# Output path reworked: the accumulator rows become the kernel's output, and the on-chip final transpose and last-tile merge are removed

A Trainium2 kernel in raw Bass, reviewed for correctness before it was run.

## The reference

~~~python
import numpy as np
import jax
import jax.numpy as jnp
def _softmax(x, axis=-1):
    return jax.nn.softmax(x, axis=axis)
def _gelu(x):
    return jax.nn.gelu(x, approximate=True)
def _silu(x):
    return jax.nn.silu(x)
def _sigmoid(x):
    return jax.nn.sigmoid(x)
def _layernorm(x, axis=-1, eps=1e-05):
    m = jnp.mean(x, axis=axis, keepdims=True)
    v = jnp.var(x, axis=axis, keepdims=True)
    return (x - m) / jnp.sqrt(v + eps)
def _scatter_add(tgt, idx, src, axis=0):
    return tgt.at[idx].add(src)
def _segment_sum(src, seg, n):
    return jax.ops.segment_sum(src, seg, n)
kernel_name = 'mk_metaformer_d1_conv_nchw2048_r4_f9501d'
def setup_inputs(seed: int=0):
    np.random.seed(seed)
    _w = jnp.asarray
    def _rec_inputs():
        import jax
        import jax.numpy as jnp
        _gk = jax.random.key(seed)
        x = -0.0003929 + 0.9999 * jax.random.normal(jax.random.fold_in(_gk, 1), (4, 512, 16, 32), jnp.float32)
        return x
    x = _rec_inputs()
    def _L0_conv_setup():
        import jax, jax.numpy as jnp
        import numpy as np
        B, L, H, D = (4, 512, 16, 32)
        KERNEL_SIZES = (3, 7, 15)
        C = H * D
        def _causal_dwconv(x_flat, w):
            k = w.shape[-1]
            return jax.lax.conv_general_dilated(x_flat, w, window_strides=(1,), padding=[(k - 1, 0)], dimension_numbers=('NCH', 'OIH', 'NCH'), feature_group_count=x_flat.shape[1])
        key = jax.random.key(seed)
        k0, k1, k2, k3, k4 = jax.random.split(key, 5)
        x = jax.random.normal(k0, (B, L, H, D), dtype=jnp.float32)
        w3 = jax.random.normal(k1, (C, 1, 3), dtype=jnp.float32) * 0.02
        w7 = jax.random.normal(k2, (C, 1, 7), dtype=jnp.float32) * 0.02
        w15 = jax.random.normal(k3, (C, 1, 15), dtype=jnp.float32) * 0.02
        bound = 1.0 / np.sqrt(3 * D)
        w_mix = jax.random.uniform(k4, (D, 3 * D), dtype=jnp.float32, minval=-bound, maxval=bound)
        return {'x': x, 'w3': w3, 'w7': w7, 'w15': w15, 'w_mix': w_mix}
    _L0_conv_all = _L0_conv_setup()
    _L0_conv_in = {k: v for k, v in _L0_conv_all.items() if k in ('w3', 'w7', 'w15', 'w_mix')}
    del _L0_conv_all
    def _L0_ffn_setup():
        import jax, jax.numpy as jnp
        import numpy as np
        NUM_EXPERTS = 8
        TOP_K = 2
        FFN_DIM = 512
        HIDDEN_DIM = 1024
        key = jax.random.key(seed)
        k0, k1, k2, k3, k4 = jax.random.split(key, 5)
        scale = 0.02
        return {'hidden_states': jax.random.normal(k0, (2, 256, FFN_DIM), dtype=jnp.float32), 'gate_w': jax.random.normal(k1, (NUM_EXPERTS, FFN_DIM), dtype=jnp.float32) * scale, 'w1': jax.random.normal(k2, (NUM_EXPERTS, FFN_DIM, HIDDEN_DIM), dtype=jnp.float32) * scale, 'w2': jax.random.normal(k3, (NUM_EXPERTS, HIDDEN_DIM, FFN_DIM), dtype=jnp.float32) * scale, 'w3': jax.random.normal(k4, (NUM_EXPERTS, FFN_DIM, HIDDEN_DIM), dtype=jnp.float32) * scale}
    _L0_ffn_all = _L0_ffn_setup()
    _L0_ffn_in = {k: v for k, v in _L0_ffn_all.items() if k in ('gate_w', 'w1', 'w2', 'w3')}
    del _L0_ffn_all
    return {'x': x, 'L0_conv_w3': _L0_conv_in['w3'], 'L0_conv_w7': _L0_conv_in['w7'], 'L0_conv_w15': _L0_conv_in['w15'], 'L0_conv_w_mix': _L0_conv_in['w_mix'], 'L0_ffn_gate_w': _L0_ffn_in['gate_w'], 'L0_ffn_w1': _L0_ffn_in['w1'], 'L0_ffn_w2': _L0_ffn_in['w2'], 'L0_ffn_w3': _L0_ffn_in['w3']}
def reference(x, L0_conv_w3, L0_conv_w7, L0_conv_w15, L0_conv_w_mix, L0_ffn_gate_w, L0_ffn_w1, L0_ffn_w2, L0_ffn_w3):
    import jax
    import jax.numpy as jnp
    def _L0_conv_ref(x, w3, w7, w15, w_mix):
        import jax, jax.numpy as jnp
        import numpy as np
        B, L, H, D = (4, 512, 16, 32)
        KERNEL_SIZES = (3, 7, 15)
        C = H * D
        def _causal_dwconv(x_flat, w):
            k = w.shape[-1]
            return jax.lax.conv_general_dilated(x_flat, w, window_strides=(1,), padding=[(k - 1, 0)], dimension_numbers=('NCH', 'OIH', 'NCH'), feature_group_count=x_flat.shape[1])
        b, l, h, d = x.shape
        n_scales = 3
        x_flat = x.reshape(b, l, h * d).transpose(0, 2, 1)
        outs = [_causal_dwconv(x_flat, w) for w in (w3, w7, w15)]
        y = jnp.concatenate(outs, axis=1)
        y = y.reshape(b, h, n_scales * d, l).transpose(0, 3, 1, 2)
        return jnp.einsum('blhm,dm->blhd', y, w_mix)
    def _L0_ffn_ref(hidden_states, gate_w, w1, w2, w3):
        import jax, jax.numpy as jnp
        import numpy as np
        NUM_EXPERTS = 8
        TOP_K = 2
        FFN_DIM = 512
        HIDDEN_DIM = 1024
        origin_shape = hidden_states.shape
        x = hidden_states.reshape(-1, FFN_DIM)
        n_tokens = x.shape[0]
        router_logits = x @ gate_w.T
        routing_probs = jax.nn.softmax(router_logits.astype(jnp.float32), axis=-1)
        topk_w, topk_idx = jax.lax.top_k(routing_probs, TOP_K)
        topk_w = topk_w / jnp.sum(topk_w, axis=-1, keepdims=True)
        topk_w = topk_w.astype(x.dtype)
        token_ids = jnp.arange(n_tokens)[:, None]
        full_w = jnp.zeros((n_tokens, NUM_EXPERTS), dtype=x.dtype)
        full_w = full_w.at[token_ids, topk_idx].add(topk_w)
        h = jax.nn.silu(jnp.einsum('nf,efh->enh', x, w1)) * jnp.einsum('nf,efh->enh', x, w3)
        y = jnp.einsum('enh,ehf->enf', h, w2)
        out = jnp.einsum('enf,ne->nf', y, full_w)
        return out.reshape(origin_shape)
    def _gn(v, G=32, eps=1e-05):
        B_, C_, H_, W_ = v.shape
        g = v.reshape(B_, G, C_ // G, H_, W_)
        m = jnp.mean(g, axis=(2, 3, 4), keepdims=True)
        s = jnp.var(g, axis=(2, 3, 4), keepdims=True)
        return ((g - m) / jnp.sqrt(s + eps)).reshape(v.shape)
    def _ln_c(v, eps=1e-06):
        m = jnp.mean(v, axis=1, keepdims=True)
        s = jnp.var(v, axis=1, keepdims=True)
        return (v - m) / jnp.sqrt(s + eps)
    def _ln_t(v, eps=1e-05):
        m = jnp.mean(v, axis=-1, keepdims=True)
        s = jnp.var(v, axis=-1, keepdims=True)
        return (v - m) / jnp.sqrt(s + eps)
    def _to_tokens(v):
        B_, C_, H_, W_ = v.shape
        return v.reshape(B_, C_, H_ * W_).transpose(0, 2, 1)
    def _from_tokens(t, like):
        B_, C_, H_, W_ = like.shape
        return t.transpose(0, 2, 1).reshape(B_, C_, H_, W_)
    x = x + _L0_conv_ref(_ln_c(x), L0_conv_w3, L0_conv_w7, L0_conv_w15, L0_conv_w_mix)
    t = _to_tokens(x)
    t = t + _L0_ffn_ref(_ln_t(t), L0_ffn_gate_w, L0_ffn_w1, L0_ffn_w2, L0_ffn_w3)
    x = _from_tokens(t, x)
    return x
_drawn_inputs = setup_inputs
def setup_inputs(seed=0):
    import zlib
    import numpy as np
    out = dict(_drawn_inputs(seed))
    spreads = {}
    factors = {'L0_conv_w3': 4.47, 'L0_conv_w7': 3.127}
    for name, (base, spread) in spreads.items():
        noise = np.random.default_rng([zlib.crc32(name.encode()), seed]).standard_normal(out[name].shape)
        drawn = base * np.exp(spread * noise) if base else spread * noise
        out[name] = jnp.asarray(drawn.astype(out[name].dtype))
    for name, factor in factors.items():
        out[name] = (out[name] * factor).astype(out[name].dtype)
    return out
~~~

## The kernel before

This version passed the check below.

Parts that the change does not touch are left out, as marked.

~~~python
from contextlib import ExitStack
import concourse.bass as bass
from concourse import mybir
F32 = mybir.dt.float32
F32R = mybir.dt.float32r
I32 = mybir.dt.int32
ALU = mybir.AluOpType
ACT = mybir.ActivationFunctionType
AX_X = mybir.AxisListType.X
P = 128
NB = 4
L = 512
C = 512
NQ = L // P
D = 32
NBLK = C // D
TAPS = (3, 7, 15)
NS = len(TAPS)
LAGS = tuple(NQ * -(-(k + NQ - 1) // NQ) for k in TAPS)
PAD = max(LAGS) // NQ - 1
CHUNKS = NS * max(LAGS) // NQ
WB = 3
XB = 4
NG = C // P
NT = NB * NG
E = 8
TILES = NT * 2 + E - 1
SLOT_TILES = 2 * -(-(TILES + 2) // 2)
UNITS = 6
TOKENS = NT * P
EPS_C = 1e-6
EPS_T = 1e-5
def metaformer(nc, x, w3c, w7c, w15c, w_mix, gate_w, w1, w2, w3, out):
    taps_dram = (w3c, w7c, w15c)
    x_nat = x.rearrange("b (i q) h w -> b i q (h w)", q=NQ)
    out_nat = out.rearrange("b (i q) h w -> b i q (h w)", q=NQ)
    def raw_src(e, k):
        if k < 4:
            w = (w1, w3)[k % 2]
            cols = slice(512 * (k // 2), 512 * (k // 2) + 512)
            return w[bass.ds(e, 1), :, cols].rearrange("e (i q) n -> i (e q) n", q=NQ)
        rows = slice(512 * (k - 4), 512 * (k - 4) + 512)
        return w2[bass.ds(e, 1), rows, :].rearrange("e (c p) n -> p (e c) n", p=P)
    with ExitStack() as ctx:
        def sb(name, shape, dt=F32, c=ctx):
            return c.enter_context(nc.sbuf_tensor(name, shape, dt))
        def sem(name):
            return ctx.enter_context(nc.semaphore(name))
        xn_dram = nc.dram_tensor("xn_rows", [TOKENS, L], F32, kind="Internal").ap()
        acc_dram = nc.dram_tensor("acc_rows", [TOKENS + P, L], F32, kind="Internal").ap()
        ident = sb("ident", [P, P])
        below = sb("below", [P, P])
        ones = sb("ones", [P, P])
        iota = sb("iota", [P, P])
        thresholds = sb("thresholds", [P, 16])
        rank8 = sb("rank8", [P, E])
        earlier = sb("earlier", [P, E, E])
        tokid = sb("tokid", [P, NT])
        spare = sb("spare", [P, SLOT_TILES])
        src_i = sb("src_i", [P, SLOT_TILES], I32)
        dst_i = sb("dst_i", [P, SLOT_TILES], I32)
        slot_gate = sb("slot_gate", [P, SLOT_TILES])
        gather_at = sb("gather_at", [P, 1], I32)
        add_at = sb("add_at", [P, 1], I32)
        tile_expert = sb("tile_expert", [1, TILES], I32)
        tiles_before = sb("tiles_before", [1, 1], I32)
        last_at = sb("last_at", [P, NT])
        tile_last = sb("tile_last", [1, TILES], I32)
        with ExitStack() as s:
            X = sb("X", [P, NB, NBLK, NQ, D], c=s)
        with ExitStack() as s:
            ex = sb("ex", [P, NT, E], c=s)
            base = sb("base", [P, NT, E], c=s)
            picked = sb("picked", [P, 2, NT, E], c=s)
            small = sb("small", [P, 6, 2 * NT], c=s)
            over = sb("over", [P, E, 16], c=s)
            ntile, end, start_t = (sb(n, [P, E], c=s) for n in ("ntile", "end", "start_t"))
            upto = sb("upto", [P, E, E], c=s)
            passed = sb("passed", [1, SLOT_TILES, E], c=s)
            te = sb("te", [1, 3, SLOT_TILES], c=s)
            number, empty, final, last_number = (sb(n, [P, SLOT_TILES], c=s)
                                                 for n in ("number", "empty", "final", "last_number"))
            last_token = sb("last_token", [P, 2], c=s)
            sl_i = sb("sl_i", [P, 3, 2 * NT], I32, c=s)
            sl_f = sb("sl_f", [P, 2, 2 * NT], c=s)
            gate_hi = sb("gate_hi", [P, 2 * NT], F32R, c=s)
            gate_lo = sb("gate_lo", [P, 2 * NT], c=s)
            hot = sb("hot", [P, 2 * NT, SLOT_TILES], c=s)
            hot_token = sb("hot_token", [P, 2 * NT, SLOT_TILES], F32R, c=s)
            hot_gate = sb("hot_gate", [P, 2 * NT, 2, SLOT_TILES], F32R, c=s)
        with ExitStack() as s:
            ot = sb("ot", [P, NB, NQ, C], c=s)
        sb("held1", [P, NB * NBLK * P])
        with ExitStack() as s:
            xc = sb("xc", [P, 2, NQ, P], c=s)
            xnT = sb("xnT", [P, 2, NQ, P], c=s)
            xs = sb("xs", [P, NBLK, NB, PAD + P], c=s)
            xs_hi = sb("xs_hi", [P, NBLK, NB, PAD + P], F32R, c=s)
# ... lines 99 to 110 left out
        with ExitStack() as s:
            sb("held_xc", [P, 4 * NQ * P], c=s)
            xs_lo = sb("xs_lo", [P, NBLK, NB, PAD + P], F32R, c=s)
            sb("held_xs_hi", [P, NBLK, NB, PAD + P], c=s)
            wc_lo = sb("wc_lo", [P, WB, CHUNKS * P], F32R, c=s)
        with ExitStack() as s:
            w_lo = sb("w_lo", [P, UNITS, 4, 512], F32R, c=s)
            w_hi = sb("w_hi", [P, UNITS, 4, 512], F32R, c=s)
            w_raw = sb("w_raw", [P, UNITS, 4, 512], c=s)
        with ExitStack() as s:
            sb("held_halves", [P, 2 * UNITS * 4 * 512], c=s)
            rows = sb("rows", [P, NB, NG, L], c=s)
            last_hot = sb("last_hot", [P, NT * P], F32R, c=s)
        sb("held2", [P, 3 * UNITS * 4 * 512])
        with ExitStack() as s:
            cs = sb("cs", [P, 8, NB, P], c=s)
            xnb = sb("xnb", [P, XB, NQ, P], c=s)
            masks = sb("masks", [P, 2, NT, E], c=s)
            running = sb("running", [P, NT + 1, E], c=s)
# ... lines 130 to 134 left out
        with ExitStack() as s:
            sb("held_cs", [P, (NB * 8 + XB * NQ) * P], c=s)
            bn6 = sb("bn6", [P, NBLK, 6], c=s)
            mom = sb("mom", [P, 2, 6, NBLK], c=s)
        with ExitStack() as s:
            row_hot = sb("row_hot", [P, 2 * NT, P], F32R, c=s)
        with ExitStack() as s:
            hT_hi = sb("hT_hi", [P, 2, 4, P], F32R, c=s)
            hT_lo = sb("hT_lo", [P, 2, 4, P], F32R, c=s)
            y = sb("y", [P, L], c=s)
            y_hi = sb("y_hi", [P, NQ, P], F32R, c=s)
            y_lo = sb("y_lo", [P, NQ, P], F32R, c=s)
            sb("held_row_hot", [P, 512], c=s)
            xg = sb("xg", [P, NQ, P], c=s)
            xT_hi = sb("xT_hi", [P, NQ, P], F32R, c=s)
            xT_lo = sb("xT_lo", [P, NQ, P], F32R, c=s)
            h = sb("h", [P, 2, 512], c=s)
        sb("held3", [P, 7104])
        gateT = sb("gateT", [P, NQ, E])
# ... lines 154 to 156 left out
        B = [ctx.enter_context(nc.psum_tensor(f"bank{n}", [P, 512], F32)) for n in range(8)]
# ... lines 158 to 183 left out
        raw_in = [sem(f"raw_in{k}") for k in range(UNITS)]
        hi_ready = [sem(f"hi_ready{k}") for k in range(UNITS)]
        lo_ready = [sem(f"lo_ready{k}") for k in range(UNITS)]
        xg_in, xg_ps, xT_hi_out, xT_lo_out = sem("xg_in"), sem("xg_ps"), sem("xT_hi_out"), sem("xT_lo_out")
        unit_done = sem("unit_done")
        silu_out, h_out, hT_ps, hT_hi_out, hT_lo_out = (sem("silu_out"), sem("h_out"), sem("hT_ps"),
                                                        sem("hT_hi_out"), sem("hT_lo_out"))
        y_out, y_st = sem("y_out"), sem("y_st")
        all_added = sem("all_added")
        rows_in = [sem(f"rows_in{b}") for b in range(NB)]
        y_hi_out, y_lo_out, last_hot_ready = sem("y_hi_out"), sem("y_lo_out"), sem("last_hot_ready")
        rows_ps, out_st = sem("rows_ps"), sem("out_st")
        ot_out = [sem("ot_out_act"), sem("ot_out_dve")]
        CONSTS = 8
        STEPS = NBLK + 7
        BATCHES = ((0, 4), (4, 8), (8, NT))
        def counted_at(i):
            return {BATCHES[g][1] + 7: g for g in range(len(BATCHES) - 1)}.get(i)
        def gb(n):
            return n // NB, n % NB
        def tokens(n):
            g, b = gb(n)
# ... lines 206 to 209 left out
        def high_half(eng, e, k):
            eng.wait_ge(raw_in[k], (e + 1) * 16)
            eng.activation(w_hi[:, k, :, :], w_raw[:, UNITS - 1 - k, :, :], ACT.Copy).then_inc(hi_ready[k], 1)
        def low_half(eng, e, k):
            eng.wait_ge(hi_ready[k], e + 1)
            eng.tensor_tensor(w_lo[:, k, :, :], w_raw[:, UNITS - 1 - k, :, :], w_hi[:, k, :, :],
                              ALU.subtract).then_inc(lo_ready[k], 1)
        def taps_view(n):
            at = NBLK * sum(TAPS[:n])
# ... lines 219 to 223 left out
        def wc_low(eng, i):
            cols = slice(0, head_columns(i))
            eng.wait_ge(wc_hi_out, i + 1)
            eng.tensor_tensor(wc_lo[:, i % WB, cols], wc[:, i % WB, cols], wc_hi[:, i % WB, cols],
                              ALU.subtract).then_inc(wc_lo_out, 1)
        def to_blocks(eng, copy, c):
            eng.wait_ge(x_in[c], 16 * NB)
            for b in range(NB):
                copy(X[:, b, 4 * c:4 * c + 4, :, :],
                     xin[:, c % 2, b, :, :].rearrange("p q (k d) -> p k q d", d=D)).then_inc(x_blocks[c], 1)
        def x_low(eng, c):
            eng.wait_ge(xs_hi_out, c + 1)
            blocks = slice(4 * c, 4 * c + 4)
            eng.tensor_tensor(xs_lo[:, blocks, :, :], xs[:, blocks, :, :], xs_hi[:, blocks, :, :],
                              ALU.subtract).then_inc(xs_lo_out if c < NG - 1 else last_lo_out, 1)
        OB = 6
        EARLY = 5
        block = ctx.enter_context(nc.Block())
        @block.sync
        def _(sp):
            for c in range(NG):
                if c >= 2:
                    sp.wait_ge(x_blocks[c - 2], NB)
                for b in range(NB):
                    sp.dma_start(xin[:, c % 2, b, :, :], x_nat[b][:, :, P * c:P * c + P]).then_inc(x_in[c], 16)
            def load_unit(e, k):
                sp.dma_start(w_raw[:, UNITS - 1 - k, :, :], raw_src(e, k)).then_inc(raw_in[k], 16)
            for c in range(2, NG):
                sp.wait_ge(x_blocks[c], NB)
            sp.wait_ge(mom_ps, 2 * NG)
            for k in range(UNITS):
                if k == 2:
                    sp.wait_ge(xnT_ps, NT)
                load_unit(0, k)
            with sp.Fori(1, E) as e:
                for k in range(UNITS):
                    sp.wait_ge(lo_ready[k], e)
                    load_unit(e, k)
            sp.wait_ge(tables_ready, 1)
            before = sp.value_load(tiles_before[0:1, 0:1], min_val=E - 1, max_val=TILES - 1)
            for k in range(UNITS):
                sp.wait_ge(lo_ready[k], E)
            sp.wait_ge(y_st, before * 16)
            for b in range(NB):
                sp.dma_start(rows[:, b, :, :], acc_dram[C * b:C * b + C, :].rearrange("(g p) l -> p g l", p=P)
                             ).then_inc(rows_in[b], 16)
            for m in range(NB * 2):
                for part in ot_out:
                    sp.wait_ge(part, m + 1)
                b, q = m // 2, 2 * (m % 2)
                sp.dma_start(out_nat[b][:, q:q + 2, :], ot[:, b, q:q + 2, :]).then_inc(out_st, 16)
            sp.wait_ge(out_st, 16 * NB * 2)
            sp.wait_ge(all_added, 1)
        @block.gpsimd
        def _(pool):
            steps = [0]
            def then_next(ins):
                steps[0] += 1
                ins.then_inc(pool_step, 1)
# ... lines 283 to 298 left out
            flat = dict(allow_small_or_imprecise_dtypes=True)
            pool.iota(iota[:], pattern=[[1, P]], base=0, channel_multiplier=0, **flat).then_inc(consts, 1)
            pool.iota(thresholds[:], pattern=[[P, 16]], base=0, channel_multiplier=0, **flat).then_inc(consts, 1)
            pool.iota(rank8[:], pattern=[[-1, E]], base=E, channel_multiplier=0, **flat).then_inc(consts, 1)
            pool.iota(spare[:], pattern=[[0, SLOT_TILES]], base=TOKENS + 1, channel_multiplier=1,
                      **flat).then_inc(consts, 1)
            pool.iota(tokid[:], pattern=[[P, NG], [C, NB]], base=1, channel_multiplier=1, **flat).then_inc(consts, 1)
            def multiply_taps(i):
                if i >= WB:
# ... lines 308 to 331 left out
            for i in range(EARLY, NBLK):
                multiply_taps(i)
            def gather(index):
                pool.indirect_dma_start(
                    out=xg[:].rearrange("p q i -> p (q i)"), out_offset=None, in_=xn_dram,
                    in_offset=bass.IndirectOffsetOnAxis(ap=index, axis=0)).then_inc(xg_in, 16)
            def pool_tile(t, t1, t2, added, following):
                last = pool.value_load(tile_last[0:1, bass.ds(t, 1)], min_val=0, max_val=1)
                def next_expert(k):
                    with pool.If_ne(last.val, 0):
                        low_half(pool, following, k)
                next_expert(1)
                pool.wait_ge(xg_ps, t2)
                pool.wait_ge(src_ready, 1)
                pool.tensor_copy(gather_at[:], src_i[:, bass.ds(t2, 1)]).then_inc(gather_index, 1)
                pool.wait_ge(xn_st[XB - 1], 16 * NT // XB)
                pool.wait_ge(gather_index, t2)
                gather(gather_at[:, 0:1])
                pool.wait_ge(y_out, t1)
                pool.wait_ge(tables_ready, 1)
                pool.tensor_copy(add_at[:], dst_i[:, bass.ds(t, 1)]).then_inc(add_index, 1)
                pool.wait_ge(spare_st, 16)
                pool.wait_ge(add_index, t1)
                pool.indirect_dma_start(
                    out=acc_dram, out_offset=bass.IndirectOffsetOnAxis(ap=add_at[:, 0:1], axis=0),
                    in_=y[:], in_offset=None, compute_op=ALU.add).then_inc(y_st, 16)
                pool.wait_ge(y_st, added)
            for n in range(XB):
                pool.wait_ge(xn_st[n], 16 * NT // XB)
            for b in range(NB):
                pool.wait_ge(acc_st[b], 16 * NG)
            pool.wait_ge(src_ready, 1)
            gather(src_i[:, 0:1])
            pool.wait_ge(xg_ps, 1)
            pool.tensor_copy(gather_at[:], src_i[:, 1:2]).then_inc(gather_index, 1)
            pool.wait_ge(gather_index, 1)
            gather(gather_at[:, 0:1])
            pool.wait_ge(tables_ready, 1)
            pool_tile(0, 1, 2, 16, 1)
            with pool.Fori(1, TILES) as t:
                live = pool.value_load(tile_expert[0:1, bass.ds(t, 1)], min_val=0, max_val=E)
                with pool.If_ne(live.val, 0):
                    pool_tile(t, pool.snap(t + 1), pool.snap(t + 2), pool.snap(t * 16 + 16), live)
                    pool.nop()
            pool.sem_inc(all_added, 1)
        @block.scalar
        def _(act):
            act.dma_start(mixw[:], w_mix).then_inc(small_in, 16)
            act.dma_start(gatew[:], gate_w).then_inc(small_in, 16)
            for n in range(NS):
                act.dma_start(taps_nat[n][:], taps_dram[n].rearrange("(blk m) o k -> m blk (o k)", m=D)
# ... lines 383 to 392 left out
            def x_turned(c):
                for b in range(NB):
                    act.wait_ge(xt_ps0, NB * c + b + 1)
                    act.activation(xs[:, 4 * c:4 * c + 4, b, PAD:], B[2 + b][:].rearrange("p (k i) -> p k i", i=P),
                                   ACT.Copy).then_inc(xs_out, 1)
            def deviation(c):
                act.wait_ge(var_in, c + 1)
                act.activation(mom[:, c % 2, 3, :], mom[:, c % 2, 3, :], ACT.Sqrt).then_inc(sd_out, 1)
            def x_high(c):
                act.wait_ge(xs_norm, c + 1)
                blocks = slice(4 * c, 4 * c + 4)
                act.activation(xs_hi[:, blocks, :, :], xs[:, blocks, :, :], ACT.Copy).then_inc(xs_hi_out, 1)
            def wc_high(i):
                cols = slice(0, head_columns(i))
                act.wait_ge(wc_ready, i + 1)
                act.activation(wc_hi[:, i % WB, cols], wc[:, i % WB, cols], ACT.Copy).then_inc(wc_hi_out, 1)
            def convolved(i):
                act.wait_ge(conv_ps, i + 1)
                if i >= 8:
                    act.wait_ge(ct_ps, 4 * (i // 4 - 1))
                act.activation(cs[:, i % 8, :, :], B[i % 2][:].rearrange("p (b i) -> p b i", i=P),
                               ACT.Copy).then_inc(conv_out, 1)
            x_turned(0)
            wc_high(0)
# ... lines 417 to 436 left out
            for i in range(2, STEPS):
# ... lines 438 to 440 left out
                if 0 <= n < NT:
                    act.wait_ge(tok_ps, n + 1)
                    act.activation(tokens(n), B[4 + n % 2][:], ACT.Copy).then_inc(tok_out, 1)
                    act.wait_ge(tok_out, n + 1)
                    act.dma_start(acc_dram[P * col(n):P * col(n) + P, :], tokens(n)).then_inc(acc_st[n % NB], 16)
                    if n == 0:
                        act.dma_start(acc_dram[TOKENS:, :], tokens(0)).then_inc(spare_st, 16)
                    act.wait_ge(var_in, NG + n + 1)
                    act.activation(rstd_t[:], rstd_t[:], ACT.Sqrt).then_inc(sd_out, 1)
                n = i - 6
                if 0 <= n < NT:
# ... lines 452 to 455 left out
                    if n >= 2:
                        act.wait_ge(logit_ps, n - 1)
                    act.activation(xnT[:, n % 2, :, :].rearrange("p q i -> p (q i)"), B[6][:], ACT.Copy).then_inc(xnT_out, 1)
                if 5 <= i + WB < NBLK:
                    wc_high(i + WB)
# ... lines 461 to 464 left out
            act.wait_ge(xg_ps, 1)
            act.activation(xT_hi[:], B[6][:].rearrange("p (q i) -> p q i", i=P), ACT.Copy).then_inc(xT_hi_out, 1)
            def act_tile(t, following):
                last = act.value_load(tile_last[0:1, bass.ds(t, 1)], min_val=0, max_val=1)
                def next_expert(*ks):
                    with act.If_ne(last.val, 0):
                        for k in ks:
                            act.wait_ge(unit_done, t * UNITS + (k + 1))
                            high_half(act, following, k)
                def silu(j):
                    act.wait_ge(unit_done, t * UNITS + (2 * j + 1))
                    act.activation(h[:, j, :], B[2 * j][:], ACT.Silu).then_inc(silu_out, 1)
                def hi(j):
                    act.wait_ge(hT_ps, t * 2 + (j + 1))
                    act.activation(hT_hi[:, j, :, :], B[4 + j][:].rearrange("p (c n) -> p c n", n=P),
                                   ACT.Copy).then_inc(hT_hi_out, 1)
                silu(0)
                next_expert(0, 1)
# ... lines 483 to 486 left out
                act.activation(xT_hi[:], B[6][:].rearrange("p (q i) -> p q i", i=P),
                               ACT.Copy).then_inc(xT_hi_out, 1)
                hi(1)
                next_expert(3, 4)
                act.wait_ge(unit_done, t * UNITS + UNITS)
                if isinstance(t, int):
                    act.wait_ge(gate_ready, 1)
                else:
                    act.wait_ge(y_st, t * 16)
                act.activation(y[:].rearrange("p (q i) -> p q i", i=P), B[7][:].rearrange("p (i q) -> p q i", q=NQ),
                               ACT.Copy, scale=slot_gate[:, bass.ds(t, 1)]).then_inc(y_out, 1)
                act.wait_ge(y_out, t + 1)
                act.activation(y_hi[:], y[:].rearrange("p (q i) -> p q i", i=P), ACT.Copy).then_inc(y_hi_out, 1)
                next_expert(5)
            act.wait_ge(tables_ready, 1)
            act_tile(0, 1)
            with act.Fori(1, TILES) as t:
                live = act.value_load(tile_expert[0:1, bass.ds(t, 1)], min_val=0, max_val=E)
                with act.If_ne(live.val, 0):
                    act_tile(t, live)
                    act.nop()
            for m in range(0, NB * NQ, 2):
                act.wait_ge(rows_ps, m + 1)
                act.activation(ot[:, m // NQ, m % NQ, :], B[m % OB][:], ACT.Copy).then_inc(ot_out[0], 1)
        @block.tensor
        def _(pe):
            pe.wait_ge(consts, 1)
            pe.wait_ge(mix4_ready, 1)
            for j in range(NS):
                pe.transpose(B[5][:, D * j:D * j + D], mix4[:, j, :, :].rearrange("d q m -> d (q m)"), ident[0:D, 0:D])
            for q in range(NQ):
                ins = pe.transpose(B[5][:, P + E * q:P + E * q + E], gatew[:, q::NQ], ident[0:E, 0:E])
            ins.then_inc(small_ps, 1)
            pe.wait_ge(copies_ready, 1)
# ... lines 521 to 525 left out
            def moments(c):
                for k in range(2):
                    pe.wait_ge(mom_ready, 2 * c + k + 1)
                    pe.matmul(B[6 + k][:, NBLK * c:NBLK * c + NBLK], same[:], mom[:, c % 2, (0, 4)[k], :],
                              start=True, stop=True).then_inc(mom_ps, 1)
            pe.wait_ge(pool_step, 6)
            def turn_x(c):
# ... lines 533 to 540 left out
            def conv(i):
                parts = [(blk, d) for n, blk, _ in head_parts(i) for d in range(LAGS[n] // NQ)]
                quarters = max(p[0] for p in parts) // 4 + 1
                pe.wait_ge(xs_lo_out, min(quarters, NG - 1))
                if quarters == NG:
                    pe.wait_ge(last_lo_out, 1)
# ... lines 547 to 645 left out
            def pe_tile(t, split):
                def up(k):
                    pe.wait_ge(lo_ready[k], split)
                    for c in range(4):
                        ins = product(k, xT_hi[:, c, :], xT_lo[:, c, :], k, c, c == 0, c == 3)
# ... lines 651 to 669 left out
                turn_tokens(t + 2)
                pe.wait_ge(lo_ready[4], split)
                pe.wait_ge(hT_lo_out, t * 2 + 1)
                if not isinstance(t, int):
                    pe.wait_ge(y_out, t)
                down(0, (0,))
                turn_h(1)
                down(0, (1, 2, 3)).then_inc(unit_done, 1)
                pe.wait_ge(lo_ready[5], split)
                pe.wait_ge(hT_lo_out, t * 2 + 2)
                down(1, range(4)).then_inc(unit_done, 1)
            turn_tokens(1)
            pe_tile(0, 1)
            pe.wait_ge(tables_ready, 1)
            with pe.Fori(1, TILES) as t:
                split = pe.value_load(tile_expert[0:1, bass.ds(t, 1)], min_val=0, max_val=E)
                with pe.If_ne(split.val, 0):
                    pe_tile(t, split)
            def turn_rows(m):
                b, q = divmod(m, NQ)
                pe.wait_ge(rows_in[b], 16)
                if m >= OB:
                    pe.wait_ge(ot_out[m % 2], (m - OB) // 2 + 1)
                for g in range(NG):
                    pe.matmul(B[m % OB][:, P * g:P * g + P], rows[:, b, g, P * q:P * q + P], ident[:],
                              is_transpose=True, start=(g == 0), stop=False)
            def add_last(m):
                b, q = divmod(m, NQ)
                pe.matmul(B[m % OB][:], y_hi[:, q, :], last_hot[:, C * b:C * b + C], start=False, stop=False)
                ins = pe.matmul(B[m % OB][:], y_lo[:, q, :], last_hot[:, C * b:C * b + C], start=False, stop=True)
                ins.then_inc(rows_ps, 1)
            for m in range(4):
                turn_rows(m)
            pe.wait_ge(y_lo_out, 1)
            for m in range(NB * NQ):
                if m % NQ == 0:
                    pe.wait_ge(last_hot_ready, m // NQ + 1)
                add_last(m)
                if m + 4 < NB * NQ:
                    turn_rows(m + 4)
        @block.vector
        def _(dve):
            steps = [0]
            def then_next(ins):
                steps[0] += 1
                ins.then_inc(dve_step, 1)
                dve.wait_ge(dve_step, steps[0])
            dve.wait_ge(consts, 1)
            dve.tensor_copy(copies[:], ident[0:D, 0:D].unsqueeze(1).broadcast_to([D, NQ, D])).then_inc(copies_ready, 1)
            dve.wait_ge(small_in, 32)
            dve.tensor_copy(mix4[:], mixw[:].rearrange("d (j m) -> d j m", j=NS).unsqueeze(2)
# ... lines 721 to 726 left out
            def row_moments(c):
# ... lines 728 to 734 left out
                then_next(dve.tensor_tensor(dm, bn6[:, :, 1], bn6[:, :, 4], ALU.subtract))
                dve.tensor_scalar(mean, mean, 0.5, None, ALU.mult).then_inc(mom_ready, 1)
                dve.tensor_tensor(var, bn6[:, :, 2], bn6[:, :, 5], ALU.add)
                then_next(dve.tensor_tensor(dm, dm, dm, ALU.mult))
                then_next(dve.scalar_tensor_tensor(out=var, in0=dm, scalar=P / 4.0, in1=var, op0=ALU.mult, op1=ALU.add))
            def second_moment(c):
# ... lines 741 to 745 left out
                dve.scalar_tensor_tensor(out=moment(c, 4), in0=var, scalar=1.0 / P, in1=dev,
                                         op0=ALU.mult, op1=ALU.add).then_inc(mom_ready, 1)
            def variance(c):
                dve.wait_ge(mom_ps, 2 * c + 2)
                dve.tensor_scalar(moment(c, 3), B[7][:, NBLK * c:NBLK * c + NBLK], EPS_C, None,
                                  ALU.add).then_inc(var_in, 1)
            def normalise(c):
                dev, mean_all = moment(c, 3), moment(c, 5)
# ... lines 754 to 801 left out
            for i in range(EARLY - WB, STEPS):
# ... lines 803 to 805 left out
                if 0 <= n < NT:
# ... lines 807 to 810 left out
                    dve.tensor_tensor(xc[:, n % 2, :, :].rearrange("p q (k d) -> p k q d", d=D),
                                      B[2 + n % 2][:].rearrange("p (k q d) -> p k q d", q=NQ, d=D),
                                      X[:, b, 4 * g:4 * g + 4, :, :], ALU.add).then_inc(resid, 1)
                n = i - 5
                if 0 <= n < NT:
                    dve.wait_ge(tok_out, n + 1)
                    then_next(dve.bn_stats(st6[:], tokens(n)))
                    then_next(dve.bn_aggr(mv[:], st6[:]))
                    dve.tensor_scalar(rstd_t[:], mv[:, 1:2], EPS_T, None, ALU.add).then_inc(var_in, 1)
                    dve.wait_ge(sd_out, NG + n + 1)
                    then_next(dve.reciprocal(rstd_t[:], rstd_t[:]))
                    if n >= XB:
                        dve.wait_ge(xn_st[n % XB], 16 * (n // XB))
                        dve.wait_ge(xnT_ps, n + 1 - XB)
                    dve.tensor_scalar(xnb[:, n % XB, :, :].rearrange("p q i -> p (q i)"), tokens(n), mv[:, 0:1], rstd_t[:],
                                      ALU.subtract, ALU.mult).then_inc(xn_ready, 1)
                n = i - 7
                if 0 <= n < NT:
# ... lines 829 to 836 left out
            for b in range(2):
                dve.wait_ge(acc_st[b], 16 * NG)
            cnt = running[:, NT, :]
            then_next(dve.tensor_tensor(over[:], cnt.unsqueeze(2).broadcast_to([P, E, 16]),
# ... lines 841 to 855 left out
            def hot_rows(k):
                pairs = slice(8 * k, 8 * k + 8)
                dve.tensor_tensor(row_hot[:, pairs, :], iota[:].unsqueeze(1).broadcast_to([P, 8, P]),
                                  sl_f[:, 1, pairs].unsqueeze(2).broadcast_to([P, 8, P]), ALU.is_equal).then_inc(rows_hot, 1)
            for b in range(2, NB):
                dve.wait_ge(acc_st[b], 16 * NG)
            for j in range(2):
                pairs = slice(NT * j, NT * j + NT)
# ... lines 864 to 877 left out
            dve.wait_ge(slot_ps, 1)
            dve.tensor_scalar(src_i[:], B[2][:, 0:SLOT_TILES], 1.0, 0.0, ALU.subtract, ALU.max).then_inc(src_ready, 1)
            dve.tensor_copy(number[:], B[2][:, 0:SLOT_TILES])
            dve.tensor_scalar(live, expert, float(E), None, ALU.is_lt)
            then_next(dve.tensor_scalar(following, expert, 1.0, None, ALU.add))
            dve.tensor_tensor(tile_expert[:], following[:, 0:TILES], live[:, 0:TILES], ALU.mult)
            dve.tensor_scalar(expert, expert, float(E - 1), None, ALU.min)
            then_next(dve.tensor_scalar(last_token[:, 0:1], end[:, E - 1:E], 1.0, None, ALU.subtract))
            dve.tensor_copy(tiles_before[:], last_token[0:1, 0:1])
            dve.tensor_tensor(tile_last[:], expert[:, 1:TILES + 1], expert[:, 0:TILES], ALU.subtract)
            then_next(dve.tensor_scalar(final[:], iota[:, 0:SLOT_TILES], last_token[:, 0:1], None, ALU.is_equal))
            dve.tensor_scalar(empty[:], number[:], 0.0, None, ALU.is_equal)
            then_next(dve.tensor_tensor(last_number[:], final[:], number[:], ALU.mult))
            dve.tensor_tensor(empty[:], empty[:], final[:], ALU.max)
            then_next(dve.tensor_reduce(last_token[:, 1:2], last_number[:], AX_X, ALU.add))
            dve.tensor_tensor(number[:], number[:], last_number[:], ALU.subtract)
            then_next(dve.tensor_tensor(empty[:], empty[:], spare[:], ALU.mult))
            then_next(dve.tensor_scalar(last_token[:, 1:2], last_token[:, 1:2], 1.0, None, ALU.subtract))
            dve.tensor_scalar(last_at[:], thresholds[:, 0:NT], last_token[:, 1:2], -1.0, ALU.subtract, ALU.mult)
            dve.scalar_tensor_tensor(out=dst_i[:], in0=number[:], scalar=-1.0, in1=empty[:],
                                     op0=ALU.add, op1=ALU.add).then_inc(tables_ready, 1)
            def xT_rest(n):
                dve.wait_ge(xT_hi_out, n)
                dve.tensor_tensor(xT_lo[:], B[6][:].rearrange("p (q i) -> p q i", i=P), xT_hi[:],
                                  ALU.subtract).then_inc(xT_lo_out, 1)
            dve.tensor_tensor(ex[:], logits[:],
                              top1[:].unsqueeze(2).broadcast_to([P, NT, E]), ALU.subtract).then_inc(ex_in, 1)
            total, rsum, psum2 = (small[:, k, 0:NT] for k in range(3))
            pk, gate = (small[:, k, :] for k in (3, 4))
# ... lines 907 to 922 left out
            ins.then_inc(gates_hot, 1)
            def dve_tile(t, following):
                last = dve.value_load(tile_last[0:1, bass.ds(t, 1)], min_val=0, max_val=1)
                def next_expert(*ks):
# ... lines 927 to 929 left out
                def gate_up(j):
                    dve.wait_ge(silu_out, t * 2 + (j + 1))
                    dve.wait_ge(unit_done, t * UNITS + (2 * j + 2))
                    dve.tensor_tensor(h[:, j, :], B[2 * j + 1][:], h[:, j, :], ALU.mult).then_inc(h_out, 1)
                def rest_of_hT(j):
                    dve.wait_ge(hT_hi_out, t * 2 + (j + 1))
                    dve.tensor_tensor(hT_lo[:, j, :, :], B[4 + j][:].rearrange("p (c n) -> p c n", n=P),
                                      hT_hi[:, j, :, :], ALU.subtract).then_inc(hT_lo_out, 1)
                gate_up(0)
                next_expert(0)
# ... lines 940 to 947 left out
            then_next(dve.tensor_copy(slot_gate[:], B[5][:, SLOT_TILES:2 * SLOT_TILES]))
            dve.tensor_tensor(slot_gate[:], slot_gate[:], B[5][:, 0:SLOT_TILES], ALU.add).then_inc(gate_ready, 1)
            dve_tile(0, 1)
            with dve.Fori(1, TILES) as t:
                live = dve.value_load(tile_expert[0:1, bass.ds(t, 1)], min_val=0, max_val=E)
                with dve.If_ne(live.val, 0):
                    dve_tile(t, live)
                    dve.nop()
            before = dve.value_load(tiles_before[0:1, 0:1], min_val=E - 1, max_val=TILES - 1)
            dve.wait_ge(y_hi_out, before + 1)
            dve.tensor_tensor(y_lo[:], y[:].rearrange("p (q i) -> p q i", i=P), y_hi[:], ALU.subtract).then_inc(y_lo_out, 1)
            for k in range(UNITS):
                dve.wait_ge(lo_ready[k], E)
            for k in range(NT):
                ins = dve.tensor_scalar(last_hot[:, P * k:P * k + P], iota[:], last_at[:, k:k + 1], None, ALU.is_equal)
                if k % NG == NG - 1:
                    ins.then_inc(last_hot_ready, 1)
            for m in range(1, NB * NQ, 2):
                dve.wait_ge(rows_ps, m + 1)
                dve.tensor_copy(ot[:, m // NQ, m % NQ, :], B[m % OB][:]).then_inc(ot_out[1], 1)
_INS = ["x", "L0_conv_w3", "L0_conv_w7", "L0_conv_w15", "L0_conv_w_mix", "L0_ffn_gate_w",
        "L0_ffn_w1", "L0_ffn_w2", "L0_ffn_w3"]
def kernel(**inputs):
    import numpy as _np
    import concourse.bacc as _bacc
    from concourse import mybir as _mybir
    from concourse.bass_utils import run_bass_kernel_spmd as _run
    nc = _bacc.Bacc("TRN2", target_bir_lowering=False, num_devices=1)
    arrays, args = {}, []
    for name in _INS:
        a = _np.ascontiguousarray(inputs[name])
        arrays[f"in_{name}"] = a
        args.append(nc.dram_tensor(f"in_{name}", a.shape, _mybir.dt.from_np(a.dtype), kind="ExternalInput").ap())
    args.append(nc.dram_tensor("out_x", inputs["x"].shape, F32, kind="ExternalOutput").ap())
    metaformer(nc, *args)
    r = _run(nc, [arrays], core_ids=[0])
    return r.results[0]["out_x"]
~~~

## The change

The token-major accumulator, which the residual stores initialise and the expert tiles add into, becomes the external output tensor itself, with 128 spare rows for empty slots. Every expert tile, the last included, is scattered into it by the accumulating indirect DMA, so the on-chip reload, transpose, one-hot merge of the last tile and final store all go away. The host drops the spare rows and permutes the result back to the input layout. The Pool engine no longer waits for its own scatter at the end of a tile, because the scalar engine's wait before overwriting `y` already orders consecutive scatters.

~~~diff
--- before.py
+++ after.py
@@ -32,9 +32,8 @@
 EPS_T = 1e-5
 def metaformer(nc, x, w3c, w7c, w15c, w_mix, gate_w, w1, w2, w3, out):
     taps_dram = (w3c, w7c, w15c)
     x_nat = x.rearrange("b (i q) h w -> b i q (h w)", q=NQ)
-    out_nat = out.rearrange("b (i q) h w -> b i q (h w)", q=NQ)
     def raw_src(e, k):
         if k < 4:
             w = (w1, w3)[k % 2]
             cols = slice(512 * (k // 2), 512 * (k // 2) + 512)
@@ -46,9 +45,9 @@
             return c.enter_context(nc.sbuf_tensor(name, shape, dt))
         def sem(name):
             return ctx.enter_context(nc.semaphore(name))
         xn_dram = nc.dram_tensor("xn_rows", [TOKENS, L], F32, kind="Internal").ap()
-        acc_dram = nc.dram_tensor("acc_rows", [TOKENS + P, L], F32, kind="Internal").ap()
+        acc_dram = out
         ident = sb("ident", [P, P])
         below = sb("below", [P, P])
         ones = sb("ones", [P, P])
         iota = sb("iota", [P, P])
@@ -62,11 +61,10 @@
         slot_gate = sb("slot_gate", [P, SLOT_TILES])
         gather_at = sb("gather_at", [P, 1], I32)
         add_at = sb("add_at", [P, 1], I32)
         tile_expert = sb("tile_expert", [1, TILES], I32)
-        tiles_before = sb("tiles_before", [1, 1], I32)
-        last_at = sb("last_at", [P, NT])
         tile_last = sb("tile_last", [1, TILES], I32)
+        all_tiles = sb("all_tiles", [1, 1], I32)
         with ExitStack() as s:
             X = sb("X", [P, NB, NBLK, NQ, D], c=s)
         with ExitStack() as s:
             ex = sb("ex", [P, NT, E], c=s)
@@ -77,20 +75,16 @@
             ntile, end, start_t = (sb(n, [P, E], c=s) for n in ("ntile", "end", "start_t"))
             upto = sb("upto", [P, E, E], c=s)
             passed = sb("passed", [1, SLOT_TILES, E], c=s)
             te = sb("te", [1, 3, SLOT_TILES], c=s)
-            number, empty, final, last_number = (sb(n, [P, SLOT_TILES], c=s)
-                                                 for n in ("number", "empty", "final", "last_number"))
-            last_token = sb("last_token", [P, 2], c=s)
+            number, empty = (sb(n, [P, SLOT_TILES], c=s) for n in ("number", "empty"))
             sl_i = sb("sl_i", [P, 3, 2 * NT], I32, c=s)
             sl_f = sb("sl_f", [P, 2, 2 * NT], c=s)
             gate_hi = sb("gate_hi", [P, 2 * NT], F32R, c=s)
             gate_lo = sb("gate_lo", [P, 2 * NT], c=s)
             hot = sb("hot", [P, 2 * NT, SLOT_TILES], c=s)
             hot_token = sb("hot_token", [P, 2 * NT, SLOT_TILES], F32R, c=s)
             hot_gate = sb("hot_gate", [P, 2 * NT, 2, SLOT_TILES], F32R, c=s)
-        with ExitStack() as s:
-            ot = sb("ot", [P, NB, NQ, C], c=s)
         sb("held1", [P, NB * NBLK * P])
         with ExitStack() as s:
             xc = sb("xc", [P, 2, NQ, P], c=s)
             xnT = sb("xnT", [P, 2, NQ, P], c=s)
@@ -116,12 +110,8 @@
         with ExitStack() as s:
             w_lo = sb("w_lo", [P, UNITS, 4, 512], F32R, c=s)
             w_hi = sb("w_hi", [P, UNITS, 4, 512], F32R, c=s)
             w_raw = sb("w_raw", [P, UNITS, 4, 512], c=s)
-        with ExitStack() as s:
-            sb("held_halves", [P, 2 * UNITS * 4 * 512], c=s)
-            rows = sb("rows", [P, NB, NG, L], c=s)
-            last_hot = sb("last_hot", [P, NT * P], F32R, c=s)
         sb("held2", [P, 3 * UNITS * 4 * 512])
         with ExitStack() as s:
             cs = sb("cs", [P, 8, NB, P], c=s)
             xnb = sb("xnb", [P, XB, NQ, P], c=s)
@@ -141,11 +131,9 @@
         with ExitStack() as s:
             hT_hi = sb("hT_hi", [P, 2, 4, P], F32R, c=s)
             hT_lo = sb("hT_lo", [P, 2, 4, P], F32R, c=s)
             y = sb("y", [P, L], c=s)
-            y_hi = sb("y_hi", [P, NQ, P], F32R, c=s)
-            y_lo = sb("y_lo", [P, NQ, P], F32R, c=s)
-            sb("held_row_hot", [P, 512], c=s)
+            sb("held_row_hot", [P, 1536], c=s)
             xg = sb("xg", [P, NQ, P], c=s)
             xT_hi = sb("xT_hi", [P, NQ, P], F32R, c=s)
             xT_lo = sb("xT_lo", [P, NQ, P], F32R, c=s)
             h = sb("h", [P, 2, 512], c=s)
@@ -189,12 +177,8 @@
         silu_out, h_out, hT_ps, hT_hi_out, hT_lo_out = (sem("silu_out"), sem("h_out"), sem("hT_ps"),
                                                         sem("hT_hi_out"), sem("hT_lo_out"))
         y_out, y_st = sem("y_out"), sem("y_st")
         all_added = sem("all_added")
-        rows_in = [sem(f"rows_in{b}") for b in range(NB)]
-        y_hi_out, y_lo_out, last_hot_ready = sem("y_hi_out"), sem("y_lo_out"), sem("last_hot_ready")
-        rows_ps, out_st = sem("rows_ps"), sem("out_st")
-        ot_out = [sem("ot_out_act"), sem("ot_out_dve")]
         CONSTS = 8
         STEPS = NBLK + 7
         BATCHES = ((0, 4), (4, 8), (8, NT))
         def counted_at(i):
@@ -235,9 +219,8 @@
             eng.wait_ge(xs_hi_out, c + 1)
             blocks = slice(4 * c, 4 * c + 4)
             eng.tensor_tensor(xs_lo[:, blocks, :, :], xs[:, blocks, :, :], xs_hi[:, blocks, :, :],
                               ALU.subtract).then_inc(xs_lo_out if c < NG - 1 else last_lo_out, 1)
-        OB = 6
         EARLY = 5
         block = ctx.enter_context(nc.Block())
         @block.sync
         def _(sp):
@@ -259,22 +242,11 @@
                 for k in range(UNITS):
                     sp.wait_ge(lo_ready[k], e)
                     load_unit(e, k)
             sp.wait_ge(tables_ready, 1)
-            before = sp.value_load(tiles_before[0:1, 0:1], min_val=E - 1, max_val=TILES - 1)
-            for k in range(UNITS):
-                sp.wait_ge(lo_ready[k], E)
-            sp.wait_ge(y_st, before * 16)
-            for b in range(NB):
-                sp.dma_start(rows[:, b, :, :], acc_dram[C * b:C * b + C, :].rearrange("(g p) l -> p g l", p=P)
-                             ).then_inc(rows_in[b], 16)
-            for m in range(NB * 2):
-                for part in ot_out:
-                    sp.wait_ge(part, m + 1)
-                b, q = m // 2, 2 * (m % 2)
-                sp.dma_start(out_nat[b][:, q:q + 2, :], ot[:, b, q:q + 2, :]).then_inc(out_st, 16)
-            sp.wait_ge(out_st, 16 * NB * 2)
-            sp.wait_ge(all_added, 1)
+            total = sp.value_load(all_tiles[0:1, 0:1], min_val=E, max_val=TILES)
+            sp.wait_ge(y_st, total * 16)
+            sp.sem_inc(all_added, 1)
         @block.gpsimd
         def _(pool):
             steps = [0]
             def then_next(ins):
@@ -334,9 +306,9 @@
             def gather(index):
                 pool.indirect_dma_start(
                     out=xg[:].rearrange("p q i -> p (q i)"), out_offset=None, in_=xn_dram,
                     in_offset=bass.IndirectOffsetOnAxis(ap=index, axis=0)).then_inc(xg_in, 16)
-            def pool_tile(t, t1, t2, added, following):
+            def pool_tile(t, t1, t2, following):
                 last = pool.value_load(tile_last[0:1, bass.ds(t, 1)], min_val=0, max_val=1)
                 def next_expert(k):
                     with pool.If_ne(last.val, 0):
                         low_half(pool, following, k)
@@ -354,9 +326,8 @@
                 pool.wait_ge(add_index, t1)
                 pool.indirect_dma_start(
                     out=acc_dram, out_offset=bass.IndirectOffsetOnAxis(ap=add_at[:, 0:1], axis=0),
                     in_=y[:], in_offset=None, compute_op=ALU.add).then_inc(y_st, 16)
-                pool.wait_ge(y_st, added)
             for n in range(XB):
                 pool.wait_ge(xn_st[n], 16 * NT // XB)
             for b in range(NB):
                 pool.wait_ge(acc_st[b], 16 * NG)
@@ -366,15 +337,14 @@
             pool.tensor_copy(gather_at[:], src_i[:, 1:2]).then_inc(gather_index, 1)
             pool.wait_ge(gather_index, 1)
             gather(gather_at[:, 0:1])
             pool.wait_ge(tables_ready, 1)
-            pool_tile(0, 1, 2, 16, 1)
+            pool_tile(0, 1, 2, 1)
             with pool.Fori(1, TILES) as t:
                 live = pool.value_load(tile_expert[0:1, bass.ds(t, 1)], min_val=0, max_val=E)
                 with pool.If_ne(live.val, 0):
-                    pool_tile(t, pool.snap(t + 1), pool.snap(t + 2), pool.snap(t * 16 + 16), live)
+                    pool_tile(t, pool.snap(t + 1), pool.snap(t + 2), live)
                     pool.nop()
-            pool.sem_inc(all_added, 1)
         @block.scalar
         def _(act):
             act.dma_start(mixw[:], w_mix).then_inc(small_in, 16)
             act.dma_start(gatew[:], gate_w).then_inc(small_in, 16)
@@ -494,21 +464,16 @@
                 else:
                     act.wait_ge(y_st, t * 16)
                 act.activation(y[:].rearrange("p (q i) -> p q i", i=P), B[7][:].rearrange("p (i q) -> p q i", q=NQ),
                                ACT.Copy, scale=slot_gate[:, bass.ds(t, 1)]).then_inc(y_out, 1)
-                act.wait_ge(y_out, t + 1)
-                act.activation(y_hi[:], y[:].rearrange("p (q i) -> p q i", i=P), ACT.Copy).then_inc(y_hi_out, 1)
                 next_expert(5)
             act.wait_ge(tables_ready, 1)
             act_tile(0, 1)
             with act.Fori(1, TILES) as t:
                 live = act.value_load(tile_expert[0:1, bass.ds(t, 1)], min_val=0, max_val=E)
                 with act.If_ne(live.val, 0):
                     act_tile(t, live)
                     act.nop()
-            for m in range(0, NB * NQ, 2):
-                act.wait_ge(rows_ps, m + 1)
-                act.activation(ot[:, m // NQ, m % NQ, :], B[m % OB][:], ACT.Copy).then_inc(ot_out[0], 1)
         @block.tensor
         def _(pe):
             pe.wait_ge(consts, 1)
             pe.wait_ge(mix4_ready, 1)
@@ -684,30 +649,8 @@
             with pe.Fori(1, TILES) as t:
                 split = pe.value_load(tile_expert[0:1, bass.ds(t, 1)], min_val=0, max_val=E)
                 with pe.If_ne(split.val, 0):
                     pe_tile(t, split)
-            def turn_rows(m):
-                b, q = divmod(m, NQ)
-                pe.wait_ge(rows_in[b], 16)
-                if m >= OB:
-                    pe.wait_ge(ot_out[m % 2], (m - OB) // 2 + 1)
-                for g in range(NG):
-                    pe.matmul(B[m % OB][:, P * g:P * g + P], rows[:, b, g, P * q:P * q + P], ident[:],
-                              is_transpose=True, start=(g == 0), stop=False)
-            def add_last(m):
-                b, q = divmod(m, NQ)
-                pe.matmul(B[m % OB][:], y_hi[:, q, :], last_hot[:, C * b:C * b + C], start=False, stop=False)
-                ins = pe.matmul(B[m % OB][:], y_lo[:, q, :], last_hot[:, C * b:C * b + C], start=False, stop=True)
-                ins.then_inc(rows_ps, 1)
-            for m in range(4):
-                turn_rows(m)
-            pe.wait_ge(y_lo_out, 1)
-            for m in range(NB * NQ):
-                if m % NQ == 0:
-                    pe.wait_ge(last_hot_ready, m // NQ + 1)
-                add_last(m)
-                if m + 4 < NB * NQ:
-                    turn_rows(m + 4)
         @block.vector
         def _(dve):
             steps = [0]
             def then_next(ins):
@@ -880,21 +823,13 @@
             dve.tensor_copy(number[:], B[2][:, 0:SLOT_TILES])
             dve.tensor_scalar(live, expert, float(E), None, ALU.is_lt)
             then_next(dve.tensor_scalar(following, expert, 1.0, None, ALU.add))
             dve.tensor_tensor(tile_expert[:], following[:, 0:TILES], live[:, 0:TILES], ALU.mult)
-            dve.tensor_scalar(expert, expert, float(E - 1), None, ALU.min)
-            then_next(dve.tensor_scalar(last_token[:, 0:1], end[:, E - 1:E], 1.0, None, ALU.subtract))
-            dve.tensor_copy(tiles_before[:], last_token[0:1, 0:1])
+            dve.tensor_copy(all_tiles[:], end[0:1, E - 1:E])
+            then_next(dve.tensor_scalar(expert, expert, float(E - 1), None, ALU.min))
             dve.tensor_tensor(tile_last[:], expert[:, 1:TILES + 1], expert[:, 0:TILES], ALU.subtract)
-            then_next(dve.tensor_scalar(final[:], iota[:, 0:SLOT_TILES], last_token[:, 0:1], None, ALU.is_equal))
-            dve.tensor_scalar(empty[:], number[:], 0.0, None, ALU.is_equal)
-            then_next(dve.tensor_tensor(last_number[:], final[:], number[:], ALU.mult))
-            dve.tensor_tensor(empty[:], empty[:], final[:], ALU.max)
-            then_next(dve.tensor_reduce(last_token[:, 1:2], last_number[:], AX_X, ALU.add))
-            dve.tensor_tensor(number[:], number[:], last_number[:], ALU.subtract)
+            then_next(dve.tensor_scalar(empty[:], number[:], 0.0, None, ALU.is_equal))
             then_next(dve.tensor_tensor(empty[:], empty[:], spare[:], ALU.mult))
-            then_next(dve.tensor_scalar(last_token[:, 1:2], last_token[:, 1:2], 1.0, None, ALU.subtract))
-            dve.tensor_scalar(last_at[:], thresholds[:, 0:NT], last_token[:, 1:2], -1.0, ALU.subtract, ALU.mult)
             dve.scalar_tensor_tensor(out=dst_i[:], in0=number[:], scalar=-1.0, in1=empty[:],
                                      op0=ALU.add, op1=ALU.add).then_inc(tables_ready, 1)
             def xT_rest(n):
                 dve.wait_ge(xT_hi_out, n)
@@ -952,20 +887,8 @@
                 live = dve.value_load(tile_expert[0:1, bass.ds(t, 1)], min_val=0, max_val=E)
                 with dve.If_ne(live.val, 0):
                     dve_tile(t, live)
                     dve.nop()
-            before = dve.value_load(tiles_before[0:1, 0:1], min_val=E - 1, max_val=TILES - 1)
-            dve.wait_ge(y_hi_out, before + 1)
-            dve.tensor_tensor(y_lo[:], y[:].rearrange("p (q i) -> p q i", i=P), y_hi[:], ALU.subtract).then_inc(y_lo_out, 1)
-            for k in range(UNITS):
-                dve.wait_ge(lo_ready[k], E)
-            for k in range(NT):
-                ins = dve.tensor_scalar(last_hot[:, P * k:P * k + P], iota[:], last_at[:, k:k + 1], None, ALU.is_equal)
-                if k % NG == NG - 1:
-                    ins.then_inc(last_hot_ready, 1)
-            for m in range(1, NB * NQ, 2):
-                dve.wait_ge(rows_ps, m + 1)
-                dve.tensor_copy(ot[:, m // NQ, m % NQ, :], B[m % OB][:]).then_inc(ot_out[1], 1)
 _INS = ["x", "L0_conv_w3", "L0_conv_w7", "L0_conv_w15", "L0_conv_w_mix", "L0_ffn_gate_w",
         "L0_ffn_w1", "L0_ffn_w2", "L0_ffn_w3"]
 def kernel(**inputs):
     import numpy as _np
@@ -977,8 +900,9 @@
     for name in _INS:
         a = _np.ascontiguousarray(inputs[name])
         arrays[f"in_{name}"] = a
         args.append(nc.dram_tensor(f"in_{name}", a.shape, _mybir.dt.from_np(a.dtype), kind="ExternalInput").ap())
-    args.append(nc.dram_tensor("out_x", inputs["x"].shape, F32, kind="ExternalOutput").ap())
+    args.append(nc.dram_tensor("out_x", (TOKENS + P, L), F32, kind="ExternalOutput").ap())
     metaformer(nc, *args)
     r = _run(nc, [arrays], core_ids=[0])
-    return r.results[0]["out_x"]
+    rows = r.results[0]["out_x"][:TOKENS].reshape(NB, C, NQ, P)
+    return _np.ascontiguousarray(rows.transpose(0, 3, 2, 1)).reshape(inputs["x"].shape)
~~~

## The check

The check is the build for the chip, then a run in the instruction-level simulator with its race detector on. The run must end, and the outputs must be finite and agree with the reference within bounds. The ways it can end:

A. it passes
B. a data race: two accesses to the same memory (SBUF, PSUM or DRAM) that nothing orders, a PSUM bank conflict among them
C. a semaphore race: a wait that different increments can meet, or an increment or clear that is not ordered with a wait and can change what the wait sees
D. deadlock or hang: instructions wait on each other for ever, whether the build finds the cycle, the simulator stops, or the run times out
E. NaN or inf turns up in an output or on the way
F. wrong values: finite, but they differ from the reference by more than the check allows
G. a read of memory that was never written or still holds another tile's data, or an access out of bounds
H. the build refuses the kernel: no space, an operand or instruction that the hardware rules do not allow, or a check of the builder such as low-precision accumulation
I. the chip stops the program with an error

## The review, before the run

**Consecutive scatter-adds (least trusted place).** `pool.wait_ge(y_st, added)` is gone, and top-2 routing means two tiles can add into the same output row. The remaining order runs as follows.
- The scalar engine runs `act.wait_ge(y_st, t * 16)` before it writes `y` for tile t and increments `y_out`.
- Pool runs `pool.wait_ge(y_out, t1)` before it copies `add_at` and issues scatter t.
- Scatter t therefore starts only after scatter t-1 has delivered its full 16.

This one chain protects the DRAM rows, `y` and `add_at`. Tile 0 needs no predecessor. Only one scatter is ever in flight, so partial increments of two DMAs cannot mix in `y_st`.

**Gathers running ahead.** Pool can now issue the next gather while a scatter is in flight. The gather reads `xn_dram` and writes `xg`; the scatter reads `y` and writes the output. They share no bytes and no semaphore. `gather_at` and `xg` are still guarded by `pool.wait_ge(xg_ps, t2)`. The last gather was not awaited in the passing version either.

**Removed scalar wait on `y_out`.** It only fed `y_hi`. PE's next write of bank 7 still follows `pe.wait_ge(y_out, t)`, and the rewrite of `y` follows `y_st`.

**Initial rows.** The scalar-queue stores fill all 2048 rows and the spare 128. Pool waits for `acc_st[b]` at `16 * NG` for every b, and for `spare_st` at 16, before scattering. Every output row is written before it is accumulated into.

**Completion count.** `all_tiles` copies `end[0:1, E - 1:E]`. The old code used that value minus one as the index of the last tile, with bounds E-1 to TILES-1. The new bounds E to TILES agree. Live tiles are those with `expert < E`, so exactly `end[E-1]` scatters run, counting tile 0. `sp.wait_ge(y_st, total * 16)` is reached exactly, at most 39·16 = 624. `all_added` now has an increment and no waiter, which is harmless.

**Table arithmetic on the vector engine.**
- `following` and `live` finish before `tile_expert` is formed and before `expert` is clamped in place.
- The clamp is followed by a step wait before `tile_last` reads it.
- `empty` is computed, then multiplied by `spare`, with a step wait after each.
- `number` was copied several waits earlier.
- `dst_i` is number-1 for a real slot and TOKENS+p for an empty one, so the maximum is 2175 in a 2176-row tensor. Rows within a tile are distinct.
- `tables_ready` follows the writes of `all_tiles`, `tile_expert` and `tile_last` with step waits between.

**Last tile.** The old code sent it to spare rows through `final` and added it later on PE. Both halves are removed together, so it is added once.

**SBUF layout.** `hT_hi`, `hT_lo`, `y` and the hold are 1024+1024+512+1536 = 4096 columns, equal to `row_hot` (32·128), so `xg` keeps its offset. Dropping `final`, `last_number` and `last_token` moves later routing tables down inside the 8192-column X region. The visible uses come after the residual loop, and the region shrinks. `ot`, `rows` and `last_hot` lose their users along with their allocations.

**PSUM.** Banks 0 to 5 lose their final users and no new ones appear. The early reads of bank 2 precede `xT_rest` in vector order, as before.

**Host layout.** The old path turned column `P*q+i` of row `C*b+hw` into `out[b, i*NQ+q, hw]`. The new `reshape(NB, C, NQ, P)` with `transpose(0, 3, 2, 1)` gives [b, i, q, hw], the same mapping.

**Numerics.** The last tile's gated result is now added by the fp32 accumulate that the other tiles already used. Empty slots go to spare rows that are discarded.

**Hang.** Only waits were removed, apart from the exact final count. Every remaining wait keeps its producer.

**Residual doubt.** Elided lines could name a removed symbol or rely on a literal `dve_step` count. Nothing shown does.

Chances: A 90%, B 3%, C 2%, D 1%, E 0.5%, F 1.5%, G 0.5%, H 1%, I 0.5%.

Forecast: A

## The result

The version passed the check. It also gave the right result on a Trainium2 chip.

## Why

**The scatters stay ordered without Pool's own wait.** An accumulating DMA reads its destination and writes it later, and top-2 routing lets two tiles name the same row. Empty slots make this common, because every empty slot on partition p goes to row `TOKENS` + p.

In code order, `act.wait_ge(y_st, t * 16)` stands before the activation that writes `y` and increments `y_out`. On Pool, `pool.wait_ge(y_out, t1)` stands before the copy into `add_at` and the scatter.

Counted for t = 1:
- The scalar engine waits for 16, which is tile 0's full completion.
- It then raises `y_out` to 2, and Pool's wait for t1 = 2 passes.

Tile 0 takes the `gate_ready` branch and has no earlier scatter. At most one scatter is in flight, so between scatters the deleted `pool.wait_ge(y_st, added)` repeated this order. The same chain covers the reuse of `y` and `add_at`.

A second `y` buffer with the scalar wait one tile looser would have let two accumulates overlap, and additions could be lost (not run).

**A gather may now be issued while the scatter before it is in flight.** The gather touches `xn_dram`, `xg` and `xg_in`; the scatter touches `y`, the output and `y_st`. `pool.wait_ge(xg_ps, t2)` still holds back the rewrite of `gather_at` and `xg`.

**The rows are written before they are accumulated into.** Pool waits for `acc_st[b]` at `16 * NG` for each b, and for `spare_st` at 16. Making `acc_dram` the external output changes nothing in that order. The tensor has 2176 rows and the largest index is 2175.

**The final wait counts every tile.** `all_tiles` copies `end[0:1, E - 1:E]` without the old subtraction of one. Sync waits for `total * 16`, at most 39 · 16 = 624. Keeping the subtraction would have left the last scatter with no explicit `wait_ge` for its count, since Pool's closing wait is gone (not run).

**The last tile is counted once.** Previously `final` and `last_number` sent its rows to the spare area, and PE added them through `last_hot`. Both halves are removed together. Dropping only the PE half would have lost that tile's contribution (not run).

**The offsets hold.** `y_hi` and `y_lo` took 1024 columns, and `held_row_hot` grows from 512 to 1536. The columns before `xg` remain 1024 + 1024 + 512 + 1536 = 4096, the size of `row_hot`. Without that growth `xg` would start at column 3072, inside `row_hot` (not run).

**The host permutation matches the old store.** Column P·q + i of row C·b + c belongs at `out[b, i*NQ + q, c]`. The reshape to (NB, C, NQ, P) and `transpose(0, 3, 2, 1)` give [b, i, q, c].

**What is not settled.** The pass shows that this input and routing work. It does not isolate which wait is necessary, because no run with a part left out is shown. That `end[E-1]` equals the number of live tiles, and that live tiles come first, rests partly on lines left out; the old use of the same value and the pass agree with it.

## On a chip

The simulator leaves open whether accumulates into the same row really stay apart under hardware timing; the Trainium skill's "DMA: Bandwidth & Descriptors" says an accumulate that overlaps another access of the same bytes can lose data and that the full completion increment is the ordering to wait on. The code waits for that full count, and the reported chip run gave the right result, though one result does not cover every routing or timing.

## The review in hindsight

The forecast was right. The deciding step was naming the replacement for the deleted wait: "Scatter t therefore starts only after scatter t-1 has delivered its full 16." It follows from two lines on different engines, and it covers the rows, `y` and `add_at` together.

The second useful step was the count: the old value was the index of the last tile, the new one the number of tiles, and the changed bounds agree.

One argument is thinner than it reads. "The early reads of bank 2 precede `xT_rest` in vector order" closes the matter if PE's products into bank 2 wait for `xT_lo_out`; alone it does not, because `xT_rest` itself reads bank 6. No such wait is in the lines shown, and the review did not say it was assuming it. The change did not touch this order, so the conclusion stands.

## What to carry to other kernels

When a wait on an accumulating DMA is deleted, look for another chain that makes each issue wait for the full completion count of the one before, and follow it through every engine with numbers for the first two trips. When a value changes from "index of the last" to "how many", recheck its bounds and every wait computed from it. When tensors are removed from a hand-packed region, add up the columns again so that each later tensor keeps an offset clear of data still in use.
